# A change to a kernel

A Trainium2 kernel in Tile for eight cores. Each change is traced through the code before it is run; then its result is given, and at the end why.

## The inputs

From the reference program:

~~~python
kernel_name = 'mk_decoder_postln_d1_seqx_r8_4dee4f'
~~~

The reference program's inputs, by name, type and shape, before any split over the cores:

~~~text
x: bfloat16 [16, 56, 128]
ctx_768: bfloat16 [16, 1500, 96]
L0_attn_in_proj_w: bfloat16 [128, 288]
L0_attn_conv_w: bfloat16 [4, 1, 288]
L0_attn_conv_b: bfloat16 [288]
L0_attn_theta: bfloat16 [1, 1, 32, 4, 4]
L0_attn_decay_slopes: bfloat16 [28]
L0_attn_anchor_slopes: bfloat16 [4]
L0_attn_score_scale: bfloat16 [32]
L0_attn_deriv_logits: bfloat16 [3]
L0_attn_norm_scale: bfloat16 [32]
L0_attn_W_re: bfloat16 [16, 4]
L0_attn_W_im: bfloat16 [16, 4]
L0_attn_out_proj_w: bfloat16 [128, 128]
L0_xattn_Wq: bfloat16 [128, 128]
L0_xattn_bq: bfloat16 [128]
L0_xattn_Wk: bfloat16 [96, 128]
L0_xattn_bk: bfloat16 [128]
L0_xattn_Wv: bfloat16 [96, 128]
L0_xattn_bv: bfloat16 [128]
L0_ffn_Wr: bfloat16 [8, 128]
L0_ffn_br: bfloat16 [8]
L0_ffn_W1: bfloat16 [8, 512, 128]
L0_ffn_b1: bfloat16 [8, 512]
L0_ffn_W2: bfloat16 [8, 128, 512]
L0_ffn_b2: bfloat16 [8, 128]
L0_ffn_gamma: bfloat16 [128]
L0_ffn_beta: bfloat16 [128]
~~~

## The kernel

This version passes the check below.

~~~python
import math
import concourse.bass as bass
import concourse.tile as tile
from concourse import mybir
ACT = mybir.ActivationFunctionType
OP = mybir.AluOpType
AX = mybir.AxisListType
F32 = mybir.dt.float32
F16 = mybir.dt.float16
BF = mybir.dt.bfloat16
E = mybir.EngineType
U32 = mybir.dt.uint32
I32 = mybir.dt.int32
SHARD = ("core_a", "core_b", "hbm")
MAGIC = 12582912.0
TWO_PI = 6.283185
T = 128
def input_shard_spec():
    return {
        "x": (SHARD, None, None),
        "ctx_768": (SHARD, None, None),
        "L0_ffn_W1": (SHARD, None, None),
        "L0_ffn_b1": (SHARD, None),
        "L0_ffn_W2": (SHARD, None, None),
    }
def bcast(ap, parts):
    return ap.unsqueeze(0).broadcast_to([parts] + list(ap.shape))
def kernel(tc: tile.TileContext, ins: dict, outs: list) -> None:
    nc = tc.nc
    V, S, G, PE, SY = nc.vector, nc.scalar, nc.gpsimd, nc.tensor, nc.sync
    ins = {k: v[tuple(slice(None) for _ in v.shape)] for k, v in ins.items()}
    A = {k[8:]: v for k, v in ins.items() if k.startswith("L0_attn_")}
    X = {k[9:]: v for k, v in ins.items() if k.startswith("L0_xattn_")}
    Fn = {k[7:]: v for k, v in ins.items() if k.startswith("L0_ffn_")}
    x_in, ctx_in, out = ins["x"], ins["ctx_768"], outs[0][:, :, :]
    groups = [list(range(8))]
    with (
        tc.tile_pool(name="sb", bufs=1) as sb,
        tc.tile_pool(name="ps", bufs=4, space=bass.MemoryType.PSUM) as psf,
        tc.tile_pool(name="psb", bufs=3, space=bass.MemoryType.PSUM) as psb,
        tc.tile_pool(name="psw", bufs=1, space=bass.MemoryType.PSUM) as psw,
        tc.manual_schedule(engines={E.PE, E.Activation, E.DVE, E.SP}),
    ):
        def st(shape, dt, name):
            return sb.tile(shape, dt, name=name)
        def pt(shape, dt, name):
            return psf.tile(shape, dt, name=name, tag="f")
        def pb(shape, dt, name):
            return psb.tile(shape, dt, name=name, tag="b")
        cw = st([128, 4, 288], BF, "cw")
        SY.dma_start(out=cw[:], in_=bcast(A["conv_w"].rearrange("j o c -> j (o c)"), 128))
        w_in = st([128, 288], BF, "w_in")
        S.dma_start(out=w_in[:], in_=A["in_proj_w"])
        S.preload_act_table_set("natural_log_exp_and_others")
        x_bf = st([56, 2, 128], BF, "x_bf")
        SY.dma_start(out=x_bf[:], in_=x_in.rearrange("b l d -> l b d"))
        sl = st([T, 32], BF, "sl")
        SY.dma_start(out=sl[:, 0:28], in_=bcast(A["decay_slopes"], T))
        SY.dma_start(out=sl[:, 28:32], in_=bcast(A["anchor_slopes"], T))
        ssc = st([T, 32], BF, "ssc")
        SY.dma_start(out=ssc[:], in_=bcast(A["score_scale"], T))
        dl = st([T, 3], BF, "dl")
        SY.dma_start(out=dl[:], in_=bcast(A["deriv_logits"], T))
        th = st([T, 512], BF, "th")
        SY.dma_start(out=th[:], in_=bcast(A["theta"].flatten(), T))
        wq = st([128, 128], BF, "wq")
        SY.dma_start(out=wq[:], in_=X["Wq"])
        wk = st([96, 128], BF, "wk")
        SY.dma_start(out=wk[:], in_=X["Wk"])
        wo = st([128, 128], BF, "wo")
        SY.dma_start(out=wo[:], in_=A["out_proj_w"])
        w1 = st([128, 4, 128], BF, "w1")
        SY.dma_start(out=w1[:], in_=Fn["W1"].rearrange("e (p c) d -> p (e c) d", c=4))
        b1 = st([128, 4], BF, "b1")
        SY.dma_start(out=b1[:], in_=Fn["b1"].rearrange("e (p c) -> p (e c)", c=4))
        ctr = st([125, 2, 12, 96], BF, "ctr")
        SY.dma_start(out=ctr[:].rearrange("p b c d -> p b (c d)"), in_=ctx_in.rearrange("b (p c) d -> p b (c d)", c=12))
        w2 = st([128, 512], BF, "w2")
        SY.dma_start(out=w2[:], in_=Fn["W2"].rearrange("e d f -> d (e f)"))
        bq = st([128, 1], BF, "bq")
        SY.dma_start(out=bq[:], in_=X["bq"].unsqueeze(1))
        wv = st([96, 128], BF, "wv")
        SY.dma_start(out=wv[:], in_=X["Wv"])
        bvb = st([T, 128], BF, "bvb")
        SY.dma_start(out=bvb[:], in_=bcast(X["bv"], T))
        wr = st([8, 128], BF, "wr")
        SY.dma_start(out=wr[:], in_=Fn["Wr"])
        br = st([T, 8], BF, "br")
        SY.dma_start(out=br[:], in_=bcast(Fn["br"], T))
        b2 = st([8, 128], BF, "b2")
        SY.dma_start(out=b2[:], in_=Fn["b2"])
        gam = st([T, 128], BF, "gam")
        SY.dma_start(out=gam[:], in_=bcast(Fn["gamma"], T))
        bet = st([T, 128], BF, "bet")
        SY.dma_start(out=bet[:], in_=bcast(Fn["beta"], T))
        pool_order = tc.manual_schedule(engines={E.Pool})
        pool_order.__enter__()
        wz = st([128, 128], BF, "wz")
        V.memset(wz[:], 0.0)
        p_warm = psw.tile([128, 128], F32, name="p_warm")
        def warm(n):
            for _ in range(n):
                PE.matmul(p_warm[:], wz[:], wz[:], start=True, stop=True)
        idb = st([128, 128], BF, "idb")
        V.memset(idb[:], 1.0)
        G.affine_select(out=idb[:], in_=idb[:], pattern=[[1, 128]], compare_op=OP.is_equal,
                        fill=0.0, base=0, channel_multiplier=-1)
        par = st([T, 1], I32, "par")
        G.iota(par[:], pattern=[[0, 1]], base=0, channel_multiplier=1)
        cb = st([1, 288], BF, "cb")
        G.dma_start(out=cb[:], in_=A["conv_b"].unsqueeze(0))
        wri = st([4, 2, 16], BF, "wri")
        for r, k in enumerate(("W_re", "W_im")):
            G.dma_start(out=wri[:, r], in_=A[k].rearrange("(h m) o -> h (m o)", h=4))
        nsb = st([4, 2, 4], BF, "nsb")
        G.dma_start(out=nsb[:], in_=A["norm_scale"].rearrange("(r h m) -> h r m", r=2, h=4))
        xT = st([128, 131], BF, "xT")
        V.memset(xT[:], 0.0)
        ones = st([1, 128], BF, "ones")
        V.memset(ones[:], 1.0)
        epst = st([128, 1], F32, "epst")
        V.memset(epst[:], 1e-5)
        hpi = st([T, 1], F32, "hpi")
        V.memset(hpi[:], math.pi / 2)
        lnb = st([128, 1], F32, "lnb")
        V.memset(lnb[:], -10.0 * math.log(2.0))
        x2b = st([T, 128], BF, "x2b")
        V.memset(x2b[:, 127:128], 1.0)
        tri = st([T, T], BF, "tri")
        V.memset(tri[:], 1.0)
        blk = st([128, 32, 4], BF, "blk")
        V.memset(blk[:], 1.0)
        pos0 = st([T, 1], I32, "pos0")
        V.tensor_scalar(pos0[:], par[:], 63, None, OP.bitwise_and)
        npos = st([T, 32], F32, "npos")
        V.tensor_scalar(npos[:, 0:28], pos0[:].broadcast_to([T, 28]), 55.0, -55.0, OP.min, OP.add)
        V.tensor_scalar(npos[:, 28:32], pos0[:].broadcast_to([T, 4]), 55.0, -1.0, OP.min, OP.mult)
        sel = st([4, 32, 4], BF, "sel")
        V.tensor_scalar(sel[:], idb[0:4, 0:4].unsqueeze(1).broadcast_to([4, 32, 4]), -1.0, None, OP.mult)
        cen = st([128, 128], BF, "cen")
        V.tensor_scalar(cen[:], idb[:], -1.0 / 128, None, OP.add)
        idf = st([128, 128], F32, "idf")
        V.tensor_copy(idf[:], idb[:])
        G.affine_select(out=tri[:], in_=tri[:], pattern=[[1, T]], compare_op=OP.is_ge,
                        fill=0.0, base=0, channel_multiplier=-1)
        G.memset(tri[0:64, 64:128], 0.0)
        wjg = st([128, 4, 128], BF, "wjg")
        G.tensor_tensor(wjg[:], w_in[:, 128:256].unsqueeze(1).broadcast_to([128, 4, 128]), cw[:, :, 128:256], OP.mult)
        G.affine_select(out=blk[:], in_=blk[:], pattern=[[-4, 32], [0, 4]], compare_op=OP.is_ge,
                        fill=0.0, base=0, channel_multiplier=1)
        G.affine_select(out=blk[:], in_=blk[:], pattern=[[4, 32], [0, 4]], compare_op=OP.is_ge,
                        fill=0.0, base=3, channel_multiplier=-1)
        wns4 = st([4, 8, 4], BF, "wns4")
        G.tensor_tensor(wns4[:], wri[:].rearrange("p r (m o) -> p (r m) o", o=4),
                        nsb[:].rearrange("p r m -> p (r m)").unsqueeze(2).broadcast_to([4, 8, 4]), OP.mult)
        p_wn = pb([128, 32], F32, "p_wn")
        wns = st([128, 8, 4], BF, "wns")
        bd = st([128, 8, 32, 4], BF, "bd")
        wn_mm = lambda: PE.matmul(p_wn[:], sel[:].rearrange("p k h -> p (k h)"), wns4[:].rearrange("p r o -> p (r o)"), start=True, stop=True)
        wn_cp = lambda: V.tensor_copy(wns[:].rearrange("p r o -> p (r o)"), p_wn[:])
        def pool_bd(r):
            G.tensor_tensor(bd[:, 4 * r:4 * r + 4], blk[:].unsqueeze(1).broadcast_to([128, 4, 32, 4]),
                            wns[:, 4 * r:4 * r + 4].unsqueeze(2).broadcast_to([128, 4, 32, 4]), OP.mult)
        w1m = st([128, 4, 128], BF, "w1m")
        def make_w1m():
            G.tensor_tensor(w1m[:, :, 0:127], w1[:, :, 0:127], w1[:, :, 127:128].broadcast_to([128, 4, 127]), OP.subtract)
            G.tensor_copy(w1m[:, :, 127], b1[:])
        bqx = st([128, 128], BF, "bqx")
        iot = st([T, 8], F32, "iot")
        warm(20)
        p_xT = pt([128, 2, 64], BF, "p_xT")
        for b in range(2):
            PE.transpose(p_xT[:, b, 0:56], x_bf[:, b], idb[0:56, 0:56])
        wjx = st([128, 4, 128], BF, "wjx")
        wjs = st([128, 4, 32], BF, "wjs")
        V.tensor_tensor(wjs[:], w_in[:, 256:288].unsqueeze(1).broadcast_to([128, 4, 32]), cw[:, :, 256:288], OP.mult)
        V.tensor_tensor(wjx[:], w_in[:, 0:128].unsqueeze(1).broadcast_to([128, 4, 128]), cw[:, :, 0:128], OP.mult)
        V.tensor_copy(xT[:, 3:131].rearrange("d (b l) -> d b l", b=2)[:, :, 0:56], p_xT[:, :, 0:56])
        xTv = xT[:, 3:131]
        na = st([T, 32], F32, "na")
        V.scalar_tensor_tensor(na[:], sl[:], -1.0, sl[:], OP.mult, OP.min)
        p_sr = pb([T, 32], F32, "p_sr")
        p_x = pt([T, 128], F32, "p_x")
        p_g = pt([128, T], F32, "p_g")
        warm(4)
        for j in range(4):
            PE.matmul(p_sr[:], xT[:, j:j + T], wjs[:, j], start=j == 0, stop=False)
        PE.matmul(p_sr[:], ones[:], cb[:, 256:288], start=False, stop=True)
        PE.matmul(p_x[:], ones[:], cb[:, 0:128], start=True, stop=False)
        for j in range(4):
            PE.matmul(p_x[:], xT[:, j:j + T], wjx[:, j], start=False, stop=j == 3)
        xv = p_x[:]
        warm(6)
        spe = st([T, 32], F32, "spe")
        S.activation(spe[:], na[:], ACT.Exp)
        spl = st([T, 32], F32, "spl")
        S.activation(spl[:], spe[:], ACT.Ln, bias=1.0)
        dmx = st([T, 1], F32, "dmx")
        V.tensor_reduce(dmx[:], dl[:], AX.X, OP.max, negate=True)
        s1 = st([T, 32], F32, "s1")
        V.tensor_tensor(s1[:], p_sr[:], ssc[:], OP.mult)
        sp = st([T, 32], F32, "sp")
        V.scalar_tensor_tensor(sp[:], sl[:], 0.0, spl[:], OP.max, OP.add)
        s2 = st([T, 32], F32, "s2")
        V.tensor_scalar(s2[:], s1[:], 20.0, -20.0, OP.min, OP.max)
        dec = st([T, 32], F32, "dec")
        V.tensor_tensor(dec[:], sp[:], npos[:], OP.mult)
        arg = st([T, 32], F32, "arg")
        V.tensor_tensor(arg[:], dec[:], s2[:], OP.add)
        de = st([T, 3], F32, "de")
        dsum = st([T, 1], F32, "dsum")
        S.activation(de[:], dl[:], ACT.Exp, bias=dmx[:], accum_out=dsum[:])
        pwx = st([T, 32, 4], BF, "pwx")
        S.activation(pwx[:], arg[:].unsqueeze(2).broadcast_to([T, 32, 4]), ACT.Exp)
        S.preload_act_table_set("silu_and_others")
        ph = st([T, 4, 128], F32, "ph")
        rr = st([T, 4, 128], F32, "rr")
        uu = st([T, 4, 128], F16, "uu")
        ua = st([T, 4, 128], F16, "ua")
        sc = st([T, 2, 2, 2, 128], BF, "sc")
        rem = st([T, 2, 4, 128], BF, "rem")
        thv = th[:].rearrange("t (k m) -> t m k", m=4)
        hsl = [slice(0, 2), slice(2, 4)]
        i16 = mybir.dt.int16
        for hs in hsl:
            V.scalar_tensor_tensor(ph[:, hs], xv.unsqueeze(1).broadcast_to([T, 2, 128]), 1.0 / (2 * math.pi), thv[:, hs], OP.mult, OP.mult)
        for hs in hsl:
            V.tensor_scalar(rr[:, hs], ph[:, hs], MAGIC, MAGIC, OP.add, OP.subtract)
        pl = st([T, 128], F32, "pl")
        pl2 = st([T, 128], F32, "pl2")
        pp = st([T, 128], BF, "pp")
        V.tensor_tensor(uu[:, 0:2], ph[:, 0:2], rr[:, 0:2], OP.subtract)
        V.tensor_scalar(pl[:], xv, de[:, 2:3], de[:, 1:2], OP.mult, OP.subtract)
        V.tensor_scalar(ua[:, 0:2].bitcast(i16), uu[:, 0:2].bitcast(i16), 0x7FFF, None, OP.bitwise_and)
        V.tensor_tensor(uu[:, 2:4], ph[:, 2:4], rr[:, 2:4], OP.subtract)
        V.tensor_tensor(pl2[:], pl[:], xv, OP.mult)
        V.tensor_scalar(ua[:, 2:4].bitcast(i16), uu[:, 2:4].bitcast(i16), 0x7FFF, None, OP.bitwise_and)
        for h, hs in enumerate(hsl):
            S.activation(sc[:, h, 1], uu[:, hs], ACT.Sin, scale=TWO_PI)
            S.activation(sc[:, h, 0], ua[:, hs], ACT.Sin, scale=-TWO_PI, bias=hpi[:])
        scl = 1.0 / math.sqrt(128.0)
        p_den = pt([128, T], F32, "p_den")
        PE.matmul(p_den[:], pwx[:].rearrange("t k h -> t (k h)"), tri[:], start=True, stop=True)
        warm(3)
        for j in range(4):
            PE.matmul(p_g[:], wjg[:, j], xT[:, j:j + T], start=j == 0, stop=False)
        PE.matmul(p_g[:], cb[:, 128:256], ones[:], start=False, stop=True)
        ctxT = st([96, 3, 2, 4, 125], BF, "ctxT")
        def ctx_tr(i):
            p = pb([96, 2, 4, 128], BF, f"p_t{i}")
            for b in range(2):
                for c in range(4):
                    PE.transpose(p[:, b, c, 0:125], ctr[:, b, 4 * i + c], idb[0:125, 0:125])
            return p
        p_w3 = pb([128, 3, 128], F32, "p_w3")
        PE.matmul(p_w3[:, 0], wq[:], cen[:], start=True, stop=True)
        PE.matmul(p_w3[:, 1], wo[:], idb[:], start=True, stop=True)
        PE.matmul(p_w3[:, 2, 0:96], wk[:], idb[0:96, 0:96], start=True, stop=True)
        wn_mm()
        warm(11)
        wn_cp()
        V.scalar_tensor_tensor(pp[:], pl2[:], de[:, 0:1], pwx[:].rearrange("t k h -> t (k h)"), OP.subtract, OP.mult)
        pool_bd(0)
        pool_bd(1)
        G.tensor_copy(bqx[:], bq[:].broadcast_to([128, 128]))
        make_w1m()
        wrc = st([8, 128], F32, "wrc")
        wrm = st([8, 2], F32, "wrm")
        wrT = st([128, 8], F32, "wrT")
        G.iota(iot[:], pattern=[[1, 8]], base=0, channel_multiplier=0, allow_small_or_imprecise_dtypes=True)
        pool_order.__exit__(None, None, None)
        gt = st([128, T], F32, "gt")
        S.activation(gt[:], p_g[:], ACT.Silu)
        w3 = st([128, 3, 128], BF, "w3")
        wqT, woT, wkT = w3[:, 0], w3[:, 1], w3[:, 2, 0:96]
        S.copy(w3[:].rearrange("p a b -> p (a b)")[:, 0:352], p_w3[:].rearrange("p a b -> p (a b)")[:, 0:352])
        S.preload_act_table_set("natural_log_exp_and_others")
        for h in range(2):
            V.tensor_tensor(rem[:, h], sc[:, h].rearrange("t r m k -> t (r m) k"), pp[:].unsqueeze(1).broadcast_to([T, 4, 128]), OP.mult)
        dn = st([128, T], F32, "dn")
        V.tensor_scalar(dn[:], p_den[:], 1e-4, dsum[:], OP.max, OP.mult)
        dn3 = st([128, T], F32, "dn3")
        num = st([128, 2, 4, T], BF, "num")
        sq = st([128, 2, 4, T], BF, "sq")
        p_n = []
        for h in range(2):
            p = pt([128, 4, T], F32, f"p_n{h}")
            for m in range(4):
                PE.matmul(p[:, m], rem[:, h, m], tri[:], start=True, stop=True)
            p_n.append(p)
        p_a = pb([128, 96], F32, "p_a")
        PE.matmul(p_a[:], wqT, wkT, start=True, stop=True)
        wa = st([128, 96], BF, "wa")
        p_t0 = ctx_tr(0)
        V.tensor_copy(num[:, 0], p_n[0][:])
        S.activation(sq[:, 1], p_n[1][:], ACT.Square)
        V.scalar_tensor_tensor(dn3[:], dn[:], 32e-5, dn[:], OP.mult, OP.mult)
        V.tensor_tensor(sq[:, 0], num[:, 0], num[:, 0], OP.mult)
        V.tensor_copy(num[:, 1], p_n[1][:])
        S.copy(wa[:], p_a[:])
        warm(6)
        p_y = pt([128, T], F32, "p_y")
        p_ms = pt([128, T], F32, "p_ms")
        blkf = blk[:].rearrange("p k o -> p (k o)")
        order = [(h, r, m) for h in range(2) for r in range(2) for m in range(2)]
        def y_mm(h):
            for n, (r, m) in enumerate([(0, 0), (0, 1), (1, 0), (1, 1)]):
                PE.matmul(p_y[:], bd[:, 4 * r + 2 * h + m].rearrange("p k o -> p (k o)"), num[:, h, 2 * r + m],
                          start=h == 0 and n == 0, stop=h == 1 and n == 3)
        PE.matmul(p_ms[:], idf[:], dn3[:], start=True, stop=False)
        for n in range(4):
            PE.matmul(p_ms[:], blkf, sq[:, 0, n], start=False, stop=False)
        for n in range(4):
            PE.matmul(p_ms[:], blkf, sq[:, 1, n], start=False, stop=n == 3)
        y_mm(0)
        y_mm(1)
        p_b = pb([128, 2, 96], F32, "p_b")
        PE.matmul(p_b[:, 0], woT, wa[:], start=True, stop=True)
        PE.matmul(p_b[:, 1], bqx[:], wkT, start=True, stop=True)
        V.tensor_copy(ctxT[:, 0], p_t0[:, :, :, 0:125])
        V.tensor_reduce(wrm[:, 0:1], wr[:], AX.X, OP.add)
        V.tensor_scalar(wrm[:, 1:2], wrm[:, 0:1], -1.0 / 128, None, OP.mult)
        V.tensor_scalar(wrc[:], wr[:], wrm[:, 1:2], None, OP.add)
        wsh = st([128, 8, 128], BF, "wsh")
        wall = st([128, 8, 8, 128], BF, "wall")
        cwo = st([128, 2, 96], BF, "cwo")
        lv = st([128, T], F32, "lv")
        S.activation(lv[:], p_ms[:], ACT.Ln, scale=2.0 ** -25)
        gr = st([128, T], F32, "gr")
        S.activation(gr[:], lv[:], ACT.Exp, scale=-0.5, bias=lnb[:])
        S.copy(cwo[:], p_b[:])
        yg0 = st([128, T], F32, "yg0")
        V.tensor_tensor(yg0[:], p_y[:], gt[:], OP.mult)
        yg = st([128, T], BF, "yg")
        V.tensor_tensor(yg[:], yg0[:], gr[:], OP.mult)
        p_o = pt([T, 128], F32, "p_o")
        PE.matmul(p_o[:], xTv, idb[:], start=True, stop=False)
        p_q = pt([96, T], F32, "p_q")
        PE.matmul(p_q[:], wa[:], xTv, start=True, stop=False)
        p_t1 = ctx_tr(1)
        PE.matmul(p_o[:], yg[:], wo[:], start=False, stop=True)
        PE.matmul(p_q[:], cwo[:, 0], yg[:], start=False, stop=False)
        p_t2 = ctx_tr(2)
        cnt = [0]
        def stats(src):
            i = cnt[0] = cnt[0] + 1
            bs = st([T, 6], F32, f"bs{i}")
            V.bn_stats(bs[:], src)
            mv = st([T, 2], F32, f"mv{i}")
            V.bn_aggr(mv[:], bs[:])
            l = st([T, 1], F32, f"ll{i}")
            S.activation(l[:], mv[:, 1:2], ACT.Ln, bias=epst[:])
            return mv, l
        def rstd(l):
            rs = st([T, 1], F32, f"rs{cnt[0]}")
            S.activation(rs[:], l[:], ACT.Exp, scale=-0.5)
            return rs
        mv1, l1 = stats(p_o[:])
        p_wr = pb([128, 8], F32, "p_wr")
        PE.transpose(p_wr[:], wrc[:], idf[0:8, 0:8])
        V.tensor_copy(ctxT[:, 1], p_t1[:, :, :, 0:125])
        sd1 = st([T, 1], F32, "sd1")
        S.activation(sd1[:], l1[:], ACT.Exp, scale=0.5)
        rs1 = rstd(l1)
        p_w = pb([128, 8, 128], BF, "p_w")
        zc = st([T, 96], BF, "zc")
        V.tensor_scalar(zc[:], cwo[:, 1], sd1[:], None, OP.mult)
        PE.matmul(p_q[:], zc[:], idb[:], start=False, stop=True)
        for c in range(4):
            PE.transpose(p_w[:, c], w1m[:, c], idb[:])
            PE.transpose(p_w[:, 4 + c], w2[:, c::4], idb[:])
        S.copy(ctxT[:, 2], p_t2[:, :, :, 0:125])
        qk = st([96, T], BF, "qk")
        V.tensor_scalar(qk[:], p_q[:], scl, None, OP.mult)
        V.tensor_copy(wrT[:], p_wr[:])
        S.copy(wsh[:], p_w[:])
        with tc.collective(replica_groups=groups, shared_outs=[wall[:]], sems=1) as cc:
            (recv,) = cc.sems
            inc = cc.remote_dma_broadcast_einops(wall[:].rearrange("p e c f -> p e (c f)"), wsh[:].rearrange("p c f -> p (c f)"),
                                                 remote_sem=recv, repeat="R p f -> S p R f")
            cc.wait_inc(recv, inc, acquire=[wall[:]])
        nm = st([T, 3], F32, "nm")
        nb = st([T, 3], F32, "nb")
        ssum = st([T, 3], F32, "ssum")
        ex = st([T, 12, 125], BF, "ex")
        exT = st([125, 12, T], BF, "exT")
        octT = st([96, 3, T], BF, "octT")
        x1 = st([T, 128], F32, "x1")
        x1v = st([T, 128], F32, "x1v")
        p_O = []
        p_s = []
        def scores(i):
            p = pt([T, 500], F32, f"p_s{i}")
            for b in range(2):
                PE.matmul(p[64 * b:64 * b + 64], qk[:, 64 * b:64 * b + 64], ctxT[:, i, b].rearrange("d c p -> d (c p)"), start=True, stop=True)
            p_s.append(p)
        def smax(i):
            V.tensor_reduce(nm[:, i:i + 1], p_s[i][:], AX.X, OP.max, negate=True)
            if i == 0:
                V.tensor_tensor(nb[:, 0:1], nm[:, 0:1], rs1[:], OP.mult)
            else:
                V.scalar_tensor_tensor(nb[:, i:i + 1], nm[:, i:i + 1], rs1[:], nb[:, i - 1:i], OP.mult, OP.min)
        def sexp(i):
            S.activation(ex[:, 4 * i:4 * i + 4].rearrange("q c p -> q (c p)"), p_s[i][:], ACT.Exp, bias=nb[:, i:i + 1],
                         scale=rs1[:], accum_out=ssum[:, i:i + 1])
        p_e = []
        def extr(i):
            p = pb([125, 4, T], BF, f"p_e{i}")
            for c in range(4):
                PE.transpose(p[:, c], ex[:, 4 * i + c], idb[:])
            p_e.append(p)
        p_oc = []
        def pctx(i):
            p = pt([96, T], F32, f"p_oc{i}")
            for b in range(2):
                for c in range(4):
                    PE.matmul(p[:, 64 * b:64 * b + 64], ctr[:, b, 4 * i + c], exT[:, 4 * i + c, 64 * b:64 * b + 64], start=c == 0, stop=c == 3)
            p_oc.append(p)
        def pv(i):
            p = pt([T, 128], F32, f"p_O{i}")
            PE.matmul(p[:], octT[:, i], wv[:], start=True, stop=True)
            p_O.append(p)
        V.tensor_scalar(x1[:], p_o[:], mv1[:, 0:1], rs1[:], OP.subtract, OP.mult)
        V.tensor_tensor(x1v[:], x1[:], bvb[:], OP.add)
        scores(0)
        scores(1)
        scores(2)
        warm(10)
        smax(0)
        sexp(0)
        smax(1)
        sexp(1)
        smax(2)
        sexp(2)
        extr(0)
        warm(6)
        V.tensor_copy(exT[:, 0:4], p_e[0][:])
        extr(1)
        warm(2)
        V.tensor_copy(exT[:, 4:8], p_e[1][:])
        ff = st([T, 2], F32, "ff")
        S.activation(ff[:], nb[:, 0:2], ACT.Exp, scale=-1.0, bias=nb[:, 2:3])
        pctx(0)
        warm(3)
        extr(2)
        S.copy(octT[:, 0], p_oc[0][:])
        pctx(1)
        sa = st([T, 3], F32, "sa")
        V.scalar_tensor_tensor(sa[:, 0:1], ssum[:, 0:1], ff[:, 0:1], ssum[:, 2:3], OP.mult, OP.add)
        V.scalar_tensor_tensor(sa[:, 1:2], ssum[:, 1:2], ff[:, 1:2], sa[:, 0:1], OP.mult, OP.add)
        V.tensor_copy(exT[:, 8:12], p_e[2][:])
        S.copy(octT[:, 1], p_oc[1][:])
        V.reciprocal(sa[:, 2:3], sa[:, 1:2])
        fr = st([T, 2], F32, "fr")
        V.tensor_scalar(fr[:], ff[:], sa[:, 2:3], None, OP.mult)
        pv(0)
        pctx(2)
        pv(1)
        S.copy(octT[:, 2], p_oc[2][:])
        a0 = st([T, 128], F32, "a0")
        V.scalar_tensor_tensor(a0[:], p_O[0][:], fr[:, 0:1], x1v[:], OP.mult, OP.add)
        a1 = st([T, 128], F32, "a1")
        V.scalar_tensor_tensor(a1[:], p_O[1][:], fr[:, 1:2], a0[:], OP.mult, OP.add)
        warm(3)
        pv(2)
        r2 = st([T, 128], F32, "r2")
        V.scalar_tensor_tensor(r2[:], p_O[2][:], sa[:, 2:3], a1[:], OP.mult, OP.add)
        mv2, l2 = stats(r2[:])
        p_r2 = pb([128, T], F32, "p_r2")
        PE.transpose(p_r2[:], r2[:], idf[:])
        warm(9)
        r2T = st([128, T], F32, "r2T")
        V.tensor_copy(r2T[:], p_r2[:])
        rs2 = rstd(l2)
        p_lg = pb([T, 8], F32, "p_lg")
        PE.matmul(p_lg[:], r2T[:], wrT[:], start=True, stop=True)
        V.tensor_scalar(x2b[:, 0:127], r2[:, 0:127], mv2[:, 0:1], rs2[:], OP.subtract, OP.mult)
        x2 = st([T, 128], F32, "x2")
        warm(8)
        p_x2b = pt([128, T], BF, "p_x2b")
        PE.transpose(p_x2b[:], x2b[:], idb[:])
        x2T = st([128, T], BF, "x2T")
        S.copy(x2T[:], p_x2b[:])
        hT = st([128, 8, 4, T], BF, "hT")
        p_h = [None] * 8
        def first(e):
            p_h[e] = pt([128, 4, T], F32, f"p_h{e}")
            for c in range(4):
                PE.matmul(p_h[e][:, c], wall[:, e, c], x2T[:], start=True, stop=True)
        def relu(e, eng):
            if eng is S:
                S.activation(hT[:, e], p_h[e][:], ACT.Relu)
            else:
                V.tensor_scalar(hT[:, e], p_h[e][:], 0.0, None, OP.max)
        p_oe = [None] * 8
        def second(e):
            p_oe[e] = pb([T, 128], F32, f"p_oe{e}")
            for c in range(4):
                PE.matmul(p_oe[e][:], hT[:, e, c], wall[:, e, 4 + c], start=c == 0, stop=c == 3)
        x2 = st([T, 128], F32, "x2")
        xbt = st([T, 128], F32, "xbt")
        lg = st([T, 8], F32, "lg")
        V.scalar_tensor_tensor(lg[:], p_lg[:], rs2[:], br[:], OP.mult, OP.add)
        mx = st([T, 8], F32, "mx")
        V.max(mx[:], lg[:])
        nm1 = st([T, 1], F32, "nm1")
        V.tensor_scalar(nm1[:], mx[:, 0:1], -1.0, None, OP.mult)
        ix = st([T, 8], U32, "ix")
        V.max_index(ix[:], mx[:], lg[:])
        ew = st([T, 1], F32, "ew")
        S.activation(ew[:], mx[:, 1:2], ACT.Exp, bias=nm1[:])
        V.tensor_scalar(x2[:], r2[:], mv2[:, 0:1], rs2[:], OP.subtract, OP.mult)
        G.tensor_tensor(xbt[:], x2[:], bet[:], OP.add)
        ixf = st([T, 2], F32, "ixf")
        V.tensor_copy(ixf[:], ix[:, 0:2])
        ra = st([T, 8], F32, "ra")
        rb = st([T, 8], F32, "rb")
        rw = st([T, 8], F32, "rw")
        rwb = st([T, 8], BF, "rwb")
        ew1 = st([T, 1], F32, "ew1")
        V.tensor_scalar(ew1[:], ew[:], 1.0, None, OP.add)
        V.tensor_scalar(ra[:], iot[:], ixf[:, 0:1], None, OP.is_equal)
        tw1 = st([T, 1], F32, "tw1")
        V.reciprocal(tw1[:], ew1[:])
        V.tensor_scalar(rb[:], iot[:], ixf[:, 1:2], ew[:], OP.is_equal, OP.mult)
        rab = st([T, 8], F32, "rab")
        V.tensor_tensor(rab[:], ra[:], rb[:], OP.add)
        V.tensor_scalar(rwb[:], rab[:], tw1[:], None, OP.mult)
        V.tensor_scalar(rw[:], rab[:], tw1[:], None, OP.mult)
        first(0)
        first(1)
        relu(0, S)
        first(2)
        relu(1, S)
        first(3)
        second(0)
        relu(2, V)
        relu(3, S)
        acc = [None, None]
        def combine(e):
            old, nacc = acc[e % 2], st([T, 128], F32, f"acc{e}")
            V.scalar_tensor_tensor(nacc[:], p_oe[e][:], rw[:, e:e + 1], old[:], OP.mult, OP.add)
            acc[e % 2] = nacc
        acc[0] = x2
        first(4)
        combine(0)
        p_rT = pb([8, T], BF, "p_rT")
        PE.transpose(p_rT[:], rwb[:], idb[:])
        second(1)
        rT = st([8, T], BF, "rT")
        S.copy(rT[:], p_rT[:])
        relu(4, S)
        first(5)
        second(2)
        p_b2 = pt([T, 128], F32, "p_b2")
        PE.matmul(p_b2[:], rT[:], b2[:], start=True, stop=True)
        acc[1] = st([T, 128], F32, "accb")
        V.tensor_copy(acc[1][:], p_b2[:])
        relu(5, V)
        combine(1)
        first(6)
        relu(6, S)
        second(3)
        combine(2)
        first(7)
        relu(7, S)
        combine(3)
        second(4)
        combine(4)
        second(5)
        combine(5)
        second(6)
        combine(6)
        second(7)
        accs = st([T, 128], F32, "accs")
        V.tensor_tensor(accs[:], acc[0][:], acc[1][:], OP.add)
        acc[1] = accs
        combine(7)
        acc = acc[1]
        mv3, l3 = stats(acc[:])
        rs3 = rstd(l3)
        y4 = st([T, 128], F32, "y4")
        V.scalar_tensor_tensor(y4[:], acc[:], mv3[:, 0:1], gam[:], OP.subtract, OP.mult)
        y5 = st([T, 128], F32, "y5")
        V.scalar_tensor_tensor(y5[:], y4[:], rs3[:], xbt[:], OP.mult, OP.add)
        mv4, l4 = stats(y5[:])
        rs4 = rstd(l4)
        mine = st([T, 128], BF, "mine")
        V.tensor_scalar(mine[:], y5[:], mv4[:, 0:1], rs4[:], OP.subtract, OP.mult)
        every = st([T, 8, 128], BF, "every")
        with tc.collective(replica_groups=groups, shared_outs=[every[:]], sems=1) as cc:
            (recv,) = cc.sems
            inc = cc.remote_dma_broadcast_einops(every[:], mine[:], remote_sem=recv, repeat="R p f -> S p R f")
            cc.wait_inc(recv, inc, acquire=[every[:]])
        for b in range(2):
            (SY, S)[b].dma_start(out=out.rearrange("(r b) l d -> b l r d", b=2)[b], in_=every[64 * b:64 * b + 56])
~~~

## The check

Each version is built for the chip and then run in the instruction-level simulator with its race detector on. The run must end, and the outputs must be finite and agree with the reference within bounds. A version can fail by a data race, a semaphore race, a deadlock, NaN or inf, wrong values, a read of memory that it has not written, or a refusal by the build. The simulator fills memory that was never written with NaN and refuses most reads of bytes that still belong to an earlier tile. Tile gives a tile its slot at its first write; tiles of one tag take their slots in the order in which the code first writes them, while other ready work may be reordered; a deadlock over slots is found when the kernel is built.

## Change 1, to the kernel above

~~~diff
--- before.py
+++ after.py
@@ -268,7 +268,6 @@
         wrm = st([8, 2], F32, "wrm")
         wrT = st([128, 8], F32, "wrT")
         G.iota(iot[:], pattern=[[1, 8]], base=0, channel_multiplier=0, allow_small_or_imprecise_dtypes=True)
-        pool_order.__exit__(None, None, None)
         gt = st([128, T], F32, "gt")
         S.activation(gt[:], p_g[:], ACT.Silu)
         w3 = st([128, 3, 128], BF, "w3")
@@ -298,6 +297,11 @@
         V.tensor_tensor(sq[:, 0], num[:, 0], num[:, 0], OP.mult)
         V.tensor_copy(num[:, 1], p_n[1][:])
         S.copy(wa[:], p_a[:])
+        wrj = st([8, 128], F32, "wrj")
+        S.activation(wrj[:], wr[:], ACT.Copy, accum_out=wrm[:, 0:1])
+        G.tensor_scalar(wrm[:, 1:2], wrm[:, 0:1], -1.0 / 128, None, OP.mult)
+        G.tensor_scalar(wrc[:], wr[:], wrm[:, 1:2], None, OP.add)
+        pool_order.__exit__(None, None, None)
         warm(6)
         p_y = pt([128, T], F32, "p_y")
         p_ms = pt([128, T], F32, "p_ms")
@@ -317,10 +321,6 @@
         p_b = pb([128, 2, 96], F32, "p_b")
         PE.matmul(p_b[:, 0], woT, wa[:], start=True, stop=True)
         PE.matmul(p_b[:, 1], bqx[:], wkT, start=True, stop=True)
-        V.tensor_copy(ctxT[:, 0], p_t0[:, :, :, 0:125])
-        V.tensor_reduce(wrm[:, 0:1], wr[:], AX.X, OP.add)
-        V.tensor_scalar(wrm[:, 1:2], wrm[:, 0:1], -1.0 / 128, None, OP.mult)
-        V.tensor_scalar(wrc[:], wr[:], wrm[:, 1:2], None, OP.add)
         wsh = st([128, 8, 128], BF, "wsh")
         wall = st([128, 8, 8, 128], BF, "wall")
         cwo = st([128, 2, 96], BF, "cwo")
@@ -329,6 +329,7 @@
         gr = st([128, T], F32, "gr")
         S.activation(gr[:], lv[:], ACT.Exp, scale=-0.5, bias=lnb[:])
         S.copy(cwo[:], p_b[:])
+        S.copy(ctxT[:, 0], p_t0[:, :, :, 0:125])
         yg0 = st([128, T], F32, "yg0")
         V.tensor_tensor(yg0[:], p_y[:], gt[:], OP.mult)
         yg = st([128, T], BF, "yg")
@@ -587,10 +588,11 @@
         rs4 = rstd(l4)
         mine = st([T, 128], BF, "mine")
         V.tensor_scalar(mine[:], y5[:], mv4[:, 0:1], rs4[:], OP.subtract, OP.mult)
-        every = st([T, 8, 128], BF, "every")
+        every = st([64, 8, 2, 128], BF, "every")
         with tc.collective(replica_groups=groups, shared_outs=[every[:]], sems=1) as cc:
             (recv,) = cc.sems
-            inc = cc.remote_dma_broadcast_einops(every[:], mine[:], remote_sem=recv, repeat="R p f -> S p R f")
+            inc = cc.remote_dma_broadcast_einops(every[:], mine[:], remote_sem=recv, repeat="R (p q) f -> S p R q f", sizes={"q": 2})
             cc.wait_inc(recv, inc, acquire=[every[:]])
         for b in range(2):
-            (SY, S)[b].dma_start(out=out.rearrange("(r b) l d -> b l r d", b=2)[b], in_=every[64 * b:64 * b + 56])
+            (SY, S)[b].dma_start(out=out.rearrange("(r b) (l q) d -> b l r (q d)", b=2, q=2)[b],
+                                 in_=every[32 * b:32 * b + 28].rearrange("p r q d -> p r (q d)"))
~~~

### Trace

1. The hunks, in order.
 - Hunk 1 drops `pool_order.__exit__` after the `iot` iota. Pool stays in code order for longer.
 - Hunk 2 adds tile `wrj` [8,128] F32, an ACT Copy with `accum_out=wrm[:, 0:1]`, two Pool `tensor_scalar` instructions on `wrm` and `wrc`, then the exit.
 - Hunk 3 removes four Vector instructions: the `ctxT[:, 0]` copy, the `wrm` reduce, the `wrm` scale and the `wrc` add.
 - Hunk 4 adds `S.copy(ctxT[:, 0], ...)` after `S.copy(cwo[:], p_b[:])`. It reads `p_t0`, tag "b".
 - Hunk 5 makes `every` [64, 8, 2, 128], gives the broadcast the pattern "R (p q) f -> S p R q f" with q=2, and rewrites both sides of the output DMAs.

2. Does the longer Pool scope stall anything? Pool's code order is now `bqx` copy, `make_w1m`, the `iot` iota, then the two new `tensor_scalar` instructions. The first new one waits for ACT's `wrj`, which stands behind `S.copy(wa[:], p_a[:])`. That copy waits for the `p_a` matmul, which needs `w3`, which needs `p_w3`. None of these needs the new Pool results. `bd`, `bqx` and `w1m` are issued earlier on Pool. The collectives and `xbt` come after the exit. No cycle arises here.

3. Is the ACT accumulation legal, and is it the same sum? `S.activation(wrj[:], wr[:], ACT.Copy, accum_out=wrm[:, 0:1])` reads bf16 SBUF and writes fp32 SBUF on 8 partitions. The Trainium skill's ScalarE activation tables page says the accumulator output adds fp32 results along the free dimension and works whichever table is read. Copy is described as filler in every set, and the kernel already uses `S.copy` around this point. The sum covers 128 values, as the reduce did. `de` already uses `accum_out` into a [T,1] column. `wr` comes from its DMA, so it is written before the read.

4. Are the Pool instructions legal? `G.tensor_scalar(wrm[:, 1:2], wrm[:, 0:1], -1.0 / 128, ...)` and the add with pointer scalar `wrm[:, 1:2]` touch only SBUF, on partitions 0 to 7. The second reads what the first wrote; both lie in the first Q7 core's 16 partitions, and Tile tracks the dependency in any case. `wrc` is F32 and is later read by `PE.transpose(p_wr[:], wrc[:], idf[0:8, 0:8])`, which stands well after it. Formula and dtypes equal the removed lines, so `wrT` is unchanged apart from rounding of the sum.

5. Could moving the `p_t0` evacuation block a slot? First writes on tag "b" (3 slots) run `p_sr`, `p_w3`, `p_wn`, `p_a`, `p_t0`, `p_b`, `p_t1`, `p_t2`, `p_wr`, `p_w`.
 - If the slots rotated: `p_sr` 0, `p_w3` 1, `p_wn` 2, `p_a` 0, `p_t0` 1, `p_b` 2, `p_t1` 0, `p_t2` 1, `p_wr` 2, `p_w` 0.
 - For `p_b` it is enough that `p_wn` is free, which `wn_cp` does early. `p_t1` needs `p_a` free, which `S.copy(wa)` does.
 - For `p_t2` it is enough that `p_b` or `p_t0` is free, the latter now at `S.copy(ctxT[:, 0], ...)`. ACT reaches it after `lv`, `gr` and `cwo`, which need `p_ms` and `p_b`.
 - PE writes `p_ms`, `p_y` and `p_b` before it reaches `ctx_tr(2)`.
 - The PE matmul on `yg`, ahead of `ctx_tr(2)`, needs Vector's `yg`, which needs `gr`. `gr` is ahead of the copy on ACT.
 - For `p_wr` it is enough that `p_b` and `p_t0` are free (`cwo` and the copy to `ctxT[:, 0]`), and for `p_w` that `p_t1` is free too (Vector copy after `bn_aggr`).
 Every wait points backward, so the chain ends.

6. Is the moved copy correct in shape and order? `p_t0[:, :, :, 0:125]` is [96,2,4,125] bf16 in PSUM. The destination `ctxT[:, 0]` has the same shape in SBUF. The same form is used for `S.copy(ctxT[:, 2], p_t2[:, :, :, 0:125])`, and ScalarE may read PSUM in any dtype. The reader is `scores(0)`, much later, and the RAW dependency is tracked. Two live tiles hold different banks, so no collision arises with PE's work.

7. Do the output indices agree? `mine` row t = 64b + l. With t = 2p + q, row 0 goes to partition 0, q 0; row 55 to partition 27, q 1; row 64 to partition 32, q 0; row 119 to partition 59, q 1. The store takes `every[32 * b:32 * b + 28]`: partitions 0 to 27 for b=0 and 32 to 59 for b=1, that is l from 0 to 55. The DRAM view "(r b) (l q) d -> b l r (q d)" has l=28, r=8 and a run of 256 elements, which merges since q steps 128 and d steps 1. In SBUF "p r q d -> p r (q d)" merges q step 128 with d step 1. Both sides are [28, 8, 256]. Rows 56 to 63 and 120 to 127 are sent but not stored.

8. Who writes all of `every`? Each of eight ranks R writes `every[:, R, :, :]`, which is 64 × 2 × 128 elements, equal to 128 × 128 of `mine`. The eight slots cover the tile. `wait_inc(recv, inc, acquire=[every[:]])` uses the returned `inc`. The stores read after that acquire.

9. Can the source be split as (p q) over partitions? `mine[:]` has 128 partitions, and "(p q) f" makes q a step of one partition in a non-leading dimension if it is emitted as one pattern. The Trainium skill's DMA page warns that an SBUF-side pattern whose later dimension steps whole partitions builds but mis-addresses, and advises separate DMAs. Whether the helper splits this group into transfers per q, or emits one pattern, lies in `remote_dma_broadcast_einops`, whose lines are left out. The call names the group and gives its size explicitly, so a decomposition is requested, but no printed line shows the pattern emitted. This stays a risk that the printed lines neither prove nor rule out.

10. Space: `every` grows from 2048 to 4096 bytes per partition and `wrj` adds 512. Among the large tiles are `wall` at 16 KiB, `hT`, `bd` and `num`/`sq` at a few KiB each, so the growth is small.

11. Weighing: the Pool and ACT moves close on tracked dependencies, the slot chain has no cycle, and the output index map is exact. The riskiest new access is the partition-split read of `mine`. What the lines do show in its favour is that the element counts match, `every` is fully covered and the wait uses the returned `inc`. If that read went wrong, wrong values or a refusal would appear first. The forecast is a pass, with that doubt left in the odds.

Verdict before the run: it passes the check (chance of passing: 69 in 100).

### Result

The version passed the check.

## Why change 1 passed

A near version read memory that it had not written, or went out of bounds:

~~~text
concourse.bass_interp.WorkerFailure: Worker process crashed during simulation: 1 (exit code 1), 2 (exit code 1), 3 (exit code 1), 4 (exit code 1), 5 (exit code 1), 6 (exit code 1), 7 (exit code 1), 8 (exit code 1)
Worker 1 raised RuntimeError: Attempt to read data for sbuf tensor wrm_345 (id: 79) accessed memory that's uninitialized
(The other workers' errors are in this exception's `raised`, and on stderr.)
~~~

From that version to this one:

~~~diff
--- before.py
+++ after.py
@@ -269,7 +269,4 @@
         wrT = st([128, 8], F32, "wrT")
         G.iota(iot[:], pattern=[[1, 8]], base=0, channel_multiplier=0, allow_small_or_imprecise_dtypes=True)
-        G.tensor_scalar(wrm[:, 1:2], wrm[:, 0:1], -1.0 / 128, None, OP.mult)
-        G.tensor_scalar(wrc[:], wr[:], wrm[:, 1:2], None, OP.add)
-        pool_order.__exit__(None, None, None)
         gt = st([128, T], F32, "gt")
         S.activation(gt[:], p_g[:], ACT.Silu)
@@ -303,4 +300,7 @@
         wrj = st([8, 128], F32, "wrj")
         S.activation(wrj[:], wr[:], ACT.Copy, accum_out=wrm[:, 0:1])
+        G.tensor_scalar(wrm[:, 1:2], wrm[:, 0:1], -1.0 / 128, None, OP.mult)
+        G.tensor_scalar(wrc[:], wr[:], wrm[:, 1:2], None, OP.add)
+        pool_order.__exit__(None, None, None)
         warm(6)
         p_y = pt([128, T], F32, "p_y")
~~~

The easiest place to break was the order of producer and consumer of `wrm[:, 0:1]`. The code rule is that a tile's reader must stand after its writer in the code, since Tile draws the dependency from the writes already traced. Here `S.activation(wrj[:], wr[:], ACT.Copy, accum_out=wrm[:, 0:1])` stands before `G.tensor_scalar(wrm[:, 1:2], wrm[:, 0:1], -1.0 / 128, None, OP.mult)`, so the Pool read waits for ACT.

The near version had both Pool lines just after the `iot` iota, ahead of that activation. There was then no earlier write to wait for, and the simulator reported `wrm_345` as uninitialized; the only read of that tile with no earlier write is the one of `wrm[:, 0:1]`. Moving the two lines and the scope's exit below the activation is the whole difference.

The other changes hold too. `p_t0` is freed by `S.copy(ctxT[:, 0], p_t0[:, :, :, 0:125])`, and everything ACT needs from PE before that copy is issued there ahead of `ctx_tr(2)`. The output pairs t = 2p + q on both sides: `every[32 * b:32 * b + 28]` gives 28 × 2 = 56 rows per batch. The split of `mine` over p and q by the broadcast is not in the printed code; the run shows it gave right values in the simulator.

The trace in hindsight. The forecast was right. Steps 3 and 4 name the writers of `wrm`, but close on its two columns only through "Tile tracks the dependency in any case"; step 2's "the two new `tensor_scalar` instructions. The first new one waits for ACT's `wrj`" holds because the activation is printed first, an order never stated as the deciding fact. The first-write order in step 5, the index map in step 7 and the 16384 elements in step 8 recount correctly. Step 9 rested on left-out lines of the broadcast helper; the result settles that open doubt for the simulator, not for a chip. In step 8 the wait is the later stores' own, through `acquire=[every[:]]`.

To carry over. When a reduction moves to another engine's `accum_out`, check that every reader of that column is printed after the instruction that writes it, above all readers placed inside a fixed-order engine scope.
